# Building the one-hot operands of the neighbour-count matmuls two pieces at a time, in double-buffered pair buffers

A Trainium2 kernel in raw Bass, reviewed for correctness before it was run.

## The reference

~~~python
import numpy as np
import jax
import jax.numpy as jnp
def _softmax(x, axis=-1):
    return jax.nn.softmax(x, axis=axis)
def _gelu(x):
    return jax.nn.gelu(x, approximate=True)
def _silu(x):
    return jax.nn.silu(x)
def _sigmoid(x):
    return jax.nn.sigmoid(x)
def _layernorm(x, axis=-1, eps=1e-05):
    m = jnp.mean(x, axis=axis, keepdims=True)
    v = jnp.var(x, axis=axis, keepdims=True)
    return (x - m) / jnp.sqrt(v + eps)
def _scatter_add(tgt, idx, src, axis=0):
    return tgt.at[idx].add(src)
def _segment_sum(src, seg, n):
    return jax.ops.segment_sum(src, seg, n)
kernel_name = 'mk_gnn_resnorm_d2_gnn_r16_06e600'
def setup_inputs(seed: int=0):
    np.random.seed(seed)
    _w = jnp.asarray
    def _rec_inputs():
        import jax
        import jax.numpy as jnp
        _gk = jax.random.key(seed)
        x = -0.000202 + 1 * jax.random.normal(jax.random.fold_in(_gk, 1), (3125, 128), jnp.float32)
        src = jax.random.randint(jax.random.fold_in(_gk, 2), (100000,), 0, 3125, jnp.int32)
        dst = jax.random.randint(jax.random.fold_in(_gk, 3), (100000,), 0, 3125, jnp.int32)
        _o = jnp.argsort(dst, stable=True)
        src = src[_o]
        dst = dst[_o]
        return (x, src, dst)
    x, src, dst = _rec_inputs()
    def _L0_gnn_setup():
        import jax, jax.numpy as jnp
        import numpy as np
        N_NODES = 3125
        N_EDGES = 50000
        IN_FEATS = 128
        H_FEATS = 128
        def _sage_conv(x, src, dst, W_neigh, W_self, b):
            msg = x[src]
            summed = jax.ops.segment_sum(msg, dst, num_segments=N_NODES)
            deg = jax.ops.segment_sum(jnp.ones((src.shape[0],), x.dtype), dst, num_segments=N_NODES)
            mean = summed / jnp.maximum(deg, 1.0)[:, None]
            return x @ W_self + mean @ W_neigh + b
        key = jax.random.key(seed)
        ks = jax.random.split(key, 8)
        x = jax.random.normal(ks[0], (N_NODES, IN_FEATS), dtype=jnp.float32)
        src = jax.random.randint(ks[1], (N_EDGES,), 0, N_NODES, dtype=jnp.int32)
        dst = jax.random.randint(ks[2], (N_EDGES,), 0, N_NODES, dtype=jnp.int32)
        s1 = 1.0 / np.sqrt(IN_FEATS)
        s2 = 1.0 / np.sqrt(H_FEATS)
        W_self1 = jax.random.normal(ks[3], (IN_FEATS, H_FEATS), dtype=jnp.float32) * s1
        W_neigh1 = jax.random.normal(ks[4], (IN_FEATS, H_FEATS), dtype=jnp.float32) * s1
        b1 = jnp.zeros((H_FEATS,), dtype=jnp.float32)
        W_self2 = jax.random.normal(ks[5], (H_FEATS, H_FEATS), dtype=jnp.float32) * s2
        W_neigh2 = jax.random.normal(ks[6], (H_FEATS, H_FEATS), dtype=jnp.float32) * s2
        b2 = jnp.zeros((H_FEATS,), dtype=jnp.float32)
        return {'x': x, 'src': src, 'dst': dst, 'W_self1': W_self1, 'W_neigh1': W_neigh1, 'b1': b1, 'W_self2': W_self2, 'W_neigh2': W_neigh2, 'b2': b2}
    _L0_gnn_all = _L0_gnn_setup()
    _L0_gnn_in = {k: v for k, v in _L0_gnn_all.items() if k in ('W_self1', 'W_neigh1', 'b1', 'W_self2', 'W_neigh2', 'b2')}
    del _L0_gnn_all
    def _L1_gnn_setup():
        import jax, jax.numpy as jnp
        import numpy as np
        N, E, F = (3125, 50000, 128)
        EPS_VAR = 1e-05
        EPS_LN = 1e-05
        def _layer_norm(x, w, b):
            m = jnp.mean(x, axis=-1, keepdims=True)
            v = jnp.mean((x - m) ** 2, axis=-1, keepdims=True)
            return (x - m) * jax.lax.rsqrt(v + EPS_LN) * w + b
        def _pna_conv(x, src, dst, deg, avg_log, W_pre, b_pre, W_post, b_post, W_lin, b_lin):
            Fin = x.shape[1]
            xi = x @ W_pre[:Fin]
            xj = x @ W_pre[Fin:]
            h = xi[dst] + xj[src] + b_pre
            degc = jnp.maximum(deg, 1.0)[:, None]
            mean = jax.ops.segment_sum(h, dst, N) / degc
            mean_sq = jax.ops.segment_sum(h * h, dst, N) / degc
            std = jnp.sqrt(jax.nn.relu(mean_sq - mean * mean) + EPS_VAR)
            mx = jax.ops.segment_max(h, dst, N)
            mn = jax.ops.segment_min(h, dst, N)
            has_nbr = (deg > 0)[:, None]
            mx = jnp.where(has_nbr, mx, 0.0)
            mn = jnp.where(has_nbr, mn, 0.0)
            agg = jnp.concatenate([mean, mx, mn, std], axis=-1)
            amp = jnp.log(degc + 1.0) / avg_log
            att = avg_log / jnp.log(degc + 1.0)
            out = jnp.concatenate([agg, agg * amp, agg * att], axis=-1)
            out = jnp.concatenate([x, out], axis=-1) @ W_post + b_post
            return out @ W_lin + b_lin
        key = jax.random.key(seed)
        ks = jax.random.split(key, 32)
        d = {}
        d['x'] = jax.random.normal(ks[0], (N, F), jnp.float32)
        d['edge_index'] = jax.random.randint(ks[1], (2, E), 0, N, dtype=jnp.int32)
        ki = 2
        for l in range(2):
            d[f'W_pre{l}'] = 0.05 * jax.random.normal(ks[ki], (2 * F, F), jnp.float32)
            ki += 1
            d[f'b_pre{l}'] = jnp.zeros((F,), jnp.float32)
            d[f'W_post{l}'] = 0.05 * jax.random.normal(ks[ki], (13 * F, F), jnp.float32)
            ki += 1
            d[f'b_post{l}'] = jnp.zeros((F,), jnp.float32)
            d[f'W_lin{l}'] = 0.05 * jax.random.normal(ks[ki], (F, F), jnp.float32)
            ki += 1
            d[f'b_lin{l}'] = jnp.zeros((F,), jnp.float32)
            d[f'ln_w{l}'] = jnp.ones((F,), jnp.float32)
            d[f'ln_b{l}'] = jnp.zeros((F,), jnp.float32)
        return d
    _L1_gnn_all = _L1_gnn_setup()
    _L1_gnn_in = {k: v for k, v in _L1_gnn_all.items() if k in ('W_pre0', 'b_pre0', 'W_post0', 'b_post0', 'W_lin0', 'b_lin0', 'ln_w0', 'ln_b0', 'W_pre1', 'b_pre1', 'W_post1', 'b_post1', 'W_lin1', 'b_lin1', 'ln_w1', 'ln_b1')}
    del _L1_gnn_all
    return {'x': x, 'src': src, 'dst': dst, 'L0_gnn_W_self1': _L0_gnn_in['W_self1'], 'L0_gnn_W_neigh1': _L0_gnn_in['W_neigh1'], 'L0_gnn_b1': _L0_gnn_in['b1'], 'L0_gnn_W_self2': _L0_gnn_in['W_self2'], 'L0_gnn_W_neigh2': _L0_gnn_in['W_neigh2'], 'L0_gnn_b2': _L0_gnn_in['b2'], 'L1_gnn_W_pre0': _L1_gnn_in['W_pre0'], 'L1_gnn_b_pre0': _L1_gnn_in['b_pre0'], 'L1_gnn_W_post0': _L1_gnn_in['W_post0'], 'L1_gnn_b_post0': _L1_gnn_in['b_post0'], 'L1_gnn_W_lin0': _L1_gnn_in['W_lin0'], 'L1_gnn_b_lin0': _L1_gnn_in['b_lin0'], 'L1_gnn_ln_w0': _L1_gnn_in['ln_w0'], 'L1_gnn_ln_b0': _L1_gnn_in['ln_b0'], 'L1_gnn_W_pre1': _L1_gnn_in['W_pre1'], 'L1_gnn_b_pre1': _L1_gnn_in['b_pre1'], 'L1_gnn_W_post1': _L1_gnn_in['W_post1'], 'L1_gnn_b_post1': _L1_gnn_in['b_post1'], 'L1_gnn_W_lin1': _L1_gnn_in['W_lin1'], 'L1_gnn_b_lin1': _L1_gnn_in['b_lin1'], 'L1_gnn_ln_w1': _L1_gnn_in['ln_w1'], 'L1_gnn_ln_b1': _L1_gnn_in['ln_b1']}
def reference(x, src, dst, L0_gnn_W_self1, L0_gnn_W_neigh1, L0_gnn_b1, L0_gnn_W_self2, L0_gnn_W_neigh2, L0_gnn_b2, L1_gnn_W_pre0, L1_gnn_b_pre0, L1_gnn_W_post0, L1_gnn_b_post0, L1_gnn_W_lin0, L1_gnn_b_lin0, L1_gnn_ln_w0, L1_gnn_ln_b0, L1_gnn_W_pre1, L1_gnn_b_pre1, L1_gnn_W_post1, L1_gnn_b_post1, L1_gnn_W_lin1, L1_gnn_b_lin1, L1_gnn_ln_w1, L1_gnn_ln_b1):
    import jax
    import jax.numpy as jnp
    def _L0_gnn_ref(x, src, dst, W_self1, W_neigh1, b1, W_self2, W_neigh2, b2):
        import jax, jax.numpy as jnp
        import numpy as np
        N_NODES = 3125
        N_EDGES = 50000
        IN_FEATS = 128
        H_FEATS = 128
        def _sage_conv(x, src, dst, W_neigh, W_self, b):
            msg = x[src]
            summed = jax.ops.segment_sum(msg, dst, num_segments=N_NODES)
            deg = jax.ops.segment_sum(jnp.ones((src.shape[0],), x.dtype), dst, num_segments=N_NODES)
            mean = summed / jnp.maximum(deg, 1.0)[:, None]
            return x @ W_self + mean @ W_neigh + b
        h = _sage_conv(x, src, dst, W_neigh1, W_self1, b1)
        h = jax.nn.relu(h)
        h = _sage_conv(h, src, dst, W_neigh2, W_self2, b2)
        return h
    def _L1_gnn_ref(x, edge_index, W_pre0, b_pre0, W_post0, b_post0, W_lin0, b_lin0, ln_w0, ln_b0, W_pre1, b_pre1, W_post1, b_post1, W_lin1, b_lin1, ln_w1, ln_b1):
        import jax, jax.numpy as jnp
        import numpy as np
        N, E, F = (3125, 50000, 128)
        EPS_VAR = 1e-05
        EPS_LN = 1e-05
        def _layer_norm(x, w, b):
            m = jnp.mean(x, axis=-1, keepdims=True)
            v = jnp.mean((x - m) ** 2, axis=-1, keepdims=True)
            return (x - m) * jax.lax.rsqrt(v + EPS_LN) * w + b
        def _pna_conv(x, src, dst, deg, avg_log, W_pre, b_pre, W_post, b_post, W_lin, b_lin):
            Fin = x.shape[1]
            xi = x @ W_pre[:Fin]
            xj = x @ W_pre[Fin:]
            h = xi[dst] + xj[src] + b_pre
            degc = jnp.maximum(deg, 1.0)[:, None]
            mean = jax.ops.segment_sum(h, dst, N) / degc
            mean_sq = jax.ops.segment_sum(h * h, dst, N) / degc
            std = jnp.sqrt(jax.nn.relu(mean_sq - mean * mean) + EPS_VAR)
            mx = jax.ops.segment_max(h, dst, N)
            mn = jax.ops.segment_min(h, dst, N)
            has_nbr = (deg > 0)[:, None]
            mx = jnp.where(has_nbr, mx, 0.0)
            mn = jnp.where(has_nbr, mn, 0.0)
            agg = jnp.concatenate([mean, mx, mn, std], axis=-1)
            amp = jnp.log(degc + 1.0) / avg_log
            att = avg_log / jnp.log(degc + 1.0)
            out = jnp.concatenate([agg, agg * amp, agg * att], axis=-1)
            out = jnp.concatenate([x, out], axis=-1) @ W_post + b_post
            return out @ W_lin + b_lin
        src, dst = (edge_index[0], edge_index[1])
        deg = jax.ops.segment_sum(jnp.ones(src.shape, x.dtype), dst, N)
        avg_log = jnp.mean(jnp.log(deg + 1.0))
        h = _pna_conv(x, src, dst, deg, avg_log, W_pre0, b_pre0, W_post0, b_post0, W_lin0, b_lin0)
        h = jax.nn.relu(_layer_norm(h, ln_w0, ln_b0)) + x
        h2 = _pna_conv(h, src, dst, deg, avg_log, W_pre1, b_pre1, W_post1, b_post1, W_lin1, b_lin1)
        h2 = _layer_norm(h2, ln_w1, ln_b1) + h
        return h2
    edge_index = jnp.stack([src, dst])
    x = _layernorm(x + _L0_gnn_ref(x, src, dst, L0_gnn_W_self1, L0_gnn_W_neigh1, L0_gnn_b1, L0_gnn_W_self2, L0_gnn_W_neigh2, L0_gnn_b2), axis=-1)
    x = _layernorm(x + _L1_gnn_ref(x, edge_index, L1_gnn_W_pre0, L1_gnn_b_pre0, L1_gnn_W_post0, L1_gnn_b_post0, L1_gnn_W_lin0, L1_gnn_b_lin0, L1_gnn_ln_w0, L1_gnn_ln_b0, L1_gnn_W_pre1, L1_gnn_b_pre1, L1_gnn_W_post1, L1_gnn_b_post1, L1_gnn_W_lin1, L1_gnn_b_lin1, L1_gnn_ln_w1, L1_gnn_ln_b1), axis=-1)
    return x
_drawn_inputs = setup_inputs
def setup_inputs(seed=0):
    import zlib
    import numpy as np
    out = dict(_drawn_inputs(seed))
    spreads = {'L0_gnn_b1': (0.0, 0.1),
     'L0_gnn_b2': (0.0, 0.1),
     'L1_gnn_b_pre0': (0.0, 0.278),
     'L1_gnn_b_post0': (0.0, 0.436),
     'L1_gnn_b_lin0': (0.0, 0.281),
     'L1_gnn_ln_w0': (1.0, 0.2),
     'L1_gnn_ln_b0': (0.0, 0.1),
     'L1_gnn_b_pre1': (0.0, 0.275),
     'L1_gnn_b_post1': (0.0, 0.582),
     'L1_gnn_b_lin1': (0.0, 0.268),
     'L1_gnn_ln_w1': (1.0, 0.2),
     'L1_gnn_ln_b1': (0.0, 0.1)}
    factors = {}
    for name, (base, spread) in spreads.items():
        noise = np.random.default_rng([zlib.crc32(name.encode()), seed]).standard_normal(out[name].shape)
        drawn = base * np.exp(spread * noise) if base else spread * noise
        out[name] = jnp.asarray(drawn.astype(out[name].dtype))
    for name, factor in factors.items():
        out[name] = (out[name] * factor).astype(out[name].dtype)
    return out
~~~

## The kernel before

This version passed the check below.

Parts that the change does not touch are left out, as marked.

~~~python
import concourse.bass as bass
from concourse import mybir
from contextlib import ExitStack
import itertools
F32 = mybir.dt.float32
I32 = mybir.dt.int32
BF16 = mybir.dt.bfloat16
F16 = mybir.dt.float16
ALU = mybir.AluOpType
ACT = mybir.ActivationFunctionType
AX = mybir.AxisListType
P = 128
F = 128
N = 3125
E = 100000
NB = 125
NT = N // NB
WIN = 7
STEPS = 784
NIT = STEPS // (2 * WIN)
RUN_TAIL = E - (P - 1) * STEPS
SAMPLE = 200
NS = E // SAMPLE
RUN_ROWS = [(0, 112), (112, P - 1)]
NEXT_ROWS = [(0, 112), (112, P - 2)]
NG = 5
GT = NT // NG
BATCHES = [range(0, 18), range(18, NT)]
BIG = 3.0e38
OUT_OF_RANGE = 1.0e6
EPS = 1.0e-5
assert NB * NT == N and STEPS % (2 * WIN) == 0 and P * STEPS >= E and E % SAMPLE == 0 and NG * GT == NT
SLICE = 6
PER_BLOCK = 21
STEP = 3
PIECES = PER_BLOCK // STEP
SPAN = PER_BLOCK * SLICE
WT = 2
CODES = NT * SLICE
WINDOW = WT * P
COLS = -(-NT * PER_BLOCK // P)
TURN_BANKS = [([4, 5, 6], 0), ([4, 5, 6], 1), ([7, 2, 3], 0), ([7, 2, 3], 1), ([4, 5, 6], 0)]
REC = 3
FINISH_AT = {1: [0], 2: [1, 2], 3: [3], 4: [4]}
assert NB <= SPAN <= P and PER_BLOCK % STEP == 0 and PIECES % 2 == 1 and PIECES == NG + 2
assert STEP * CODES <= 512 and CODES < 256 and CODES % 2 == 0 and len(TURN_BANKS) == COLS
REC_PAD = WINDOW
FLAG_FROM = 0.5
HALO = 64
MAX_DEGREE = HALO
REST = 344
LANE = REST + 1
LIST = 416
LEAST = REST // 2
BATCH = 4
NBATCH = REST // BATCH
LANES_RING = 6
ROUND = 1.5 * 2.0 ** 23
FIRST = 256.0
ABSENT = 2.0 ** 100
ZERO_ROW, NEUTRAL_ROW = P * REST, P * REST + 1
assert REST % BATCH == 0 and MAX_DEGREE <= FIRST / 4
SUM_RUN, EXTREME_RUN = [0, 1, 3, 5], [2, 4]
GROUPS = [range(4 * g, min(4 * g + 4, NT)) for g in range(-(-NT // 4))]
PAIRS = (NT + 1) // 2
NSLOT = len(GROUPS) * PAIRS
SELECT_BANKS = [4, 6]
PART = 5
NPART = NT // PART
RING = 3
def slot_group(s):
    return s // PAIRS
def slot_sources(s):
    i = s % PAIRS
    return range(2 * i, min(2 * i + 2, NT))
def part_of(s, a):
    return slot_group(s) * NPART + a // PART
FIRST_USE, LAST_USE = {}, {}
for _s in range(NSLOT):
# ... lines 80 to 82 left out
NPARTS = len(FIRST_USE)
FOLDS = [4, 4, 4, 2]
FOLD_TURNS = [4, 4, 4, 3]
FOLD_SLOT = len(FOLDS) + 1
X_SLOT = FOLD_SLOT + 2
PIECE0, PIECE_END, BACK = 6, NSLOT - 5, 4
AHEAD = [[] for _ in range(NSLOT)]
BEHIND = [[] for _ in range(NSLOT)]
SUM_SLOT, FRONT_SLOT = {}, {}
_left = [(_b, _a) for _b in range(NT) for _a in range(NT)]
for _s in range(PIECE0, PIECE_END):
    _fronts = list(FRONT_SLOT.values())
    _uses, _turns = _s - 2 in _fronts, _s - 1 in _fronts
    _wide = PIECE_END - _s
    _n = min(len(_left), 5 if _uses else -(-(len(_left) - 5 * _wide * NT // 80) * 80 // (_wide * (80 - NT))))
    _n = len(_left) if _s == PIECE_END - 1 else max(_n, min(4, len(_left)))
    _ahead = 0 if _uses else min(_n // 2, 2 if _turns else 4)
# ... lines 100 to 106 left out
AT_FRONT = {s: b for b, s in FRONT_SLOT.items()}
SUMMED = {s: b for b, s in SUM_SLOT.items()}
assert len(SUMMED) == NT
SPLIT_SLOT = {1: 2, 3: 3, 5: 4}
SQUARE_SLOT = {0: 0, 2: 1, 4: 2, 6: 3, 7: 4}
# ... lines 112 to 115 left out
ROWS_TO = NSLOT
_cost = [1.2 * (_s in SPLIT_SLOT or _s in SQUARE_SLOT) + 0.8 * (_s in AT_FRONT) + 1.05 * (_s - BACK in AT_FRONT)
         for _s in range(NSLOT)]
ROWS_AHEAD = [2 if _s < ROWS_TO else 0 for _s in range(NSLOT)]
ROWS_BEHIND = [0] * NSLOT
# ... lines 121 to 124 left out
SCANNED = [range(_at[_s], _at[_s + 1]) for _s in range(NSLOT)]
ROW_SLOT = {_i: _s for _s in range(NSLOT) for _i in SCANNED[_s]}
TURNED_IN = [[] for _ in range(NSLOT)]
# ... lines 128 to 132 left out
SUM, EXTREME = 0, 1
DENSE = ["sage0", "sage1", "pre0", "pre1"]
ITEMS = {"sage0": 2, "sage1": 2, "pre0": 1, "pre1": 1}
ITEM_BASE = {d: 1 + NG * sum(ITEMS[c] for c in DENSE[:i]) for i, d in enumerate(DENSE)}
EVAC = {"sage0": 1, "sage1": 1, "pre0": 0, "pre1": 0}
EVAC_BASE = {d: 1 + NG * sum(EVAC[c] for c in DENSE[:i]) for i, d in enumerate(DENSE)}
def first_root(l, g):
    return NG + g if l == 0 else 2 * NG + 2 * g
def second_root(g):
    return 2 * NG + 2 * g + 1
W_SAGE, W_PRE, W_LIN, W_POST = [0, 2], [4, 6], [8, 9], [10, 10]
W_X = 23
NW = 26
V_B, V_BPRE, V_BPOST, V_BLIN, V_LNW, V_LNB = [0, 1], [2, 7], [3, 8], [4, 9], [5, 10], [6, 11]
NV = 12
SLOT = [0, 1, 2, 1, 2]
PRE = GT
SCAN0 = 4 * WIN
def gnn_kernel(nc, x, src, dst, w_self1, w_neigh1, b1, w_self2, w_neigh2, b2,
# ... lines 152 to 154 left out
    with ctx:
        def sb(name, shape, dt=F32):
            return ctx.enter_context(nc.sbuf_tensor(name, shape, dt))
        def sem(name):
            return ctx.enter_context(nc.semaphore(name))
        tables = [nc.dram_tensor(f"table{i}", [NT * P, F], F32).ap() for i in range(3)]
        history = nc.dram_tensor("history", [P * STEPS + 1, 2 * F], F32).ap()
        rest_history = nc.dram_tensor("rest_history", [P * REST + 2, 2 * F], F32).ap()
        records = nc.dram_tensor("records", [(P * STEPS + REC_PAD) * REC], F32).ap()
        counts = nc.dram_tensor("counts", [NT, P, NT * P], BF16).ap()
        picks = nc.dram_tensor("picks", [NT, P, NT * P], BF16).ap()
        rest_rows = nc.dram_tensor("rest_rows", [P * STEPS, 1], I32).ap()
        rest_lists = nc.dram_tensor("rest_lists", [P * LIST + 4 * P, 1], I32).ap()
        saved_idx = nc.dram_tensor("saved_idx", [P, STEPS + 2 * WIN], I32).ap()
        saved_neg = nc.dram_tensor("saved_neg", [P, STEPS], F32).ap()
        fill_rows = nc.dram_tensor("fill_rows", [2, 3 * F], BF16).ap()
        x_plus_h = nc.dram_tensor("x_plus_h", [P, NT * F], F32).ap()
        spill = nc.dram_tensor("spill", [P, NT * 2 * F], F32).ap()
        X = sb("X", [P, NT, F])
        H = sb("H", [P, NT, F])
        C = sb("C", [P, NT, F])
        Y = sb("Y", [P, NT, F])
        MS = sb("MS", [P, 2, NT, F])
        MEAN, STD = MS[:, 0], MS[:, 1]
        big = sb("big", [P, NT * 3 * F])
        XS = big[:].bitcast(BF16).rearrange("p (a c f) -> p a c f", c=3, f=2 * F)
        EXT = big[:, 0:NT * 2 * F].rearrange("p (a f) -> p a f", f=2 * F)
        A = sb("A", [P, 2, NT, P], BF16)
        S = sb("S", [P, RING * 4 * PART * P], BF16)
        pick = S[:].rearrange("p (r b a d) -> p r b a d", r=RING, b=4, a=PART)
        picked = S[:, 0:2 * NT * P].rearrange("p (s q) -> p s q", s=2)
        scanned = sb("scanned", [P, max(2 * WIN * 3 * F, LANES_RING * BATCH * 2 * F)])
        lanes = scanned[:, 0:LANES_RING * BATCH * 2 * F].rearrange("p (r s f) -> p r s f", r=LANES_RING, s=BATCH)
        rowsf = scanned[:]
        rows = rowsf[:, 0:2 * WIN * F].rearrange("p (w s f) -> p w s f", w=2, s=WIN)
        histf = rowsf[:, 2 * WIN * F:2 * WIN * 3 * F]
        hist = histf.rearrange("p (w s f) -> p w s f", w=2, s=WIN)
        accs = sb("accs", [P, 2 * 2 * 512])
        top = accs[:, 0:1024].rearrange("p (h n) -> p h n", h=2)
        low = accs[:, 1024:2048].rearrange("p (h n) -> p h n", h=2)
        idx = accs[:].bitcast(I32)[:, 0:STEPS + 2 * WIN]
        neg = accs[:, STEPS + 2 * WIN:2 * STEPS + 2 * WIN]
        o = 2 * STEPS + 2 * WIN
        later = accs[:, o:o + STEPS // 2].bitcast(F16)
        assert o + STEPS // 2 <= 2048
        rest_idx = sb("rest_idx", [P, REST], I32)
        rest_neg = sb("rest_neg", [P, REST])
        operands_t = sb("operands_t", [P, 8, F])
        operands, operandsT = operands_t[:, 0:4], operands_t[:, 4:8]
        absent = operands_t[0:1, 2:5].rearrange("p a f -> p (a f)").bitcast(BF16)
        stage = sb("stage", [P, 2, WIN], I32)
        weights = sb("weights", [P, NW, F])
# ... lines 207 to 217 left out
        tiny = sb("tiny", [P, 48])
        slices = sb("slices", [P, 4 * COLS])
        stats = sb("stats", [P, 2, GT, 2])
        icol = sb("icol", [P, 5, NT], I32)
        fixI = sb("fixI", [P, 2], I32)
        flagI = sb("flagI", [1, 1], I32)
        lhs = rowsf[:, 0:2 * GT * P].rearrange("p (a b) -> p a b", a=2)
        lhs_ext = rowsf[:, 0:3 * 2 * P].rearrange("p (a b) -> p a b", a=3)
        staged = rowsf[:, 9 * P:9 * P + 2 * GT * F].rearrange("p (s t f) -> p s t f", s=2, f=F)
        o = 9 * P + 2 * GT * F
        bn = rowsf[:, o:o + 2 * GT * 6].rearrange("p (t c) -> p t c", c=6)
        squares = MS[:].rearrange("p m a f -> p (m a f)")[:, 0:2 * WIN * F]\
            .rearrange("p (w s f) -> p w s f", w=2, s=WIN)
        keep = A[:].rearrange("p s a d -> p (s a d)").bitcast(F32)[:, 0:STEPS]
        PT = STEP * WT
        hot_s = histf[:, 0:PT * P].bitcast(BF16).rearrange("p (h c t) -> p h c t", h=2, t=PT)
        o = PT * P
        plain_s = histf[:, o:o + PT * P].bitcast(BF16).rearrange("p (h c t) -> p h c t", h=2, t=PT)
        o += PT * P
        hot_c = histf[:, o:o + PT * CODES].bitcast(BF16).rearrange("p (h t c) -> p h t c", h=2, c=CODES)
        o += PT * CODES
        iota_c = histf[:, o:o + CODES // 2].bitcast(BF16)
        o += CODES // 2
        assert o <= 2 * WIN * 2 * F
        shift = rowsf[:, 0:P]
        wrap = rowsf[:, P:2 * P]
        o = 2 * P
        jcodeI = rowsf.bitcast(I32)[:, o:o + CODES]
        o += CODES
        sliceI = rowsf.bitcast(I32)[:, o:o + COLS]
        o += COLS
        slice_base = rowsf[:, o:o + NT * PER_BLOCK]
        o += NT * PER_BLOCK
        iota_s = rowsf[:, o:o + P * PT // 2].bitcast(F16).rearrange("p (c t) -> p c t", t=PT)
        o += P * PT // 2
        upper = rowsf[:, o:o + P]
        o += P
        assert o <= 2 * WIN * F
        hf, cf, yf = (t[:].rearrange("p a b -> p (a b)") for t in (H, C, Y))
        msf = MS[:].rearrange("p m a f -> p (m a f)")
        stdf = STD.rearrange("p a f -> p (a f)")
        WIDE = HALO + STEPS
        dstI = hf.bitcast(I32)[:, 0:WIDE + 1]
        ints1 = hf.bitcast(I32)[:, WIDE + 8:2 * WIDE + 8]
        kposI = hf.bitcast(I32)[:, 2 * WIDE + 8:2 * WIDE + STEPS + 8]
        jsliceI = hf.bitcast(I32)[:, 2 * WIDE + STEPS + 8:2 * WIDE + STEPS + 8 + NT * PER_BLOCK]
        dstF = cf[:, 0:WIDE + 1]
        kpos = cf[:, WIDE + 1:WIDE + 1 + STEPS]
        restart = cf[:, WIDE + 1 + STEPS:WIDE + 1 + 2 * STEPS]
        ends = stdf[:, 0:STEPS]
        x_rest = hf[:, 2 * WIDE + STEPS + 8:2 * WIDE + STEPS + 8 + GT * F].rearrange("p (a f) -> p a f", f=F)
        assert WIDE + 1 + 2 * STEPS <= NT * F and 2 * WIDE + STEPS + 8 + GT * F <= NT * F
        n = NT * PER_BLOCK * WT
        codes = hf[:, 0:n].bitcast(BF16).rearrange("p (s t u) -> p s t u", t=WT, u=2)
        lows = hf[:, n:n + n // 2].bitcast(F16).rearrange("p (s t) -> p s t", t=WT)
        heavy = hf[:, n + n // 2:2 * n].bitcast(BF16).rearrange("p (s t) -> p s t", t=WT)
        sf = S[:].bitcast(F32)
        aligned = sf[:, 0:COLS * WINDOW * REC].rearrange("p (j q) -> p j q", j=COLS)
        assert COLS * WINDOW * REC <= RING * 2 * PART * P and n % 2 == 0
        srcI = sf.bitcast(I32)[:, 0:WIDE]
        srcF = sf[:, WIDE:2 * WIDE]
        highF = sf[:, 2 * WIDE:3 * WIDE]
        assert 3 * WIDE <= RING * 2 * PART * P
        pos, same, extra = (big[:, i * WIDE:(i + 1) * WIDE] for i in range(3))
        bits, seen, taken = (big[:].bitcast(I32)[:, i * WIDE:(i + 1) * WIDE] for i in range(3, 6))
        assert 6 * WIDE <= NT * 3 * F and NT == 25
        sampI = msf.bitcast(I32)[0:1, 0:NS]
        sampF = msf[0:1, NS:2 * NS]
# ... lines 286 to 288 left out
        wchunks = msf.bitcast(I32)[:, o:o + COLS * SAMPLE].rearrange("p (j k) -> p j k", k=SAMPLE)
        assert o + COLS * SAMPLE <= 2 * NT * F
        assert COLS * NS % 2 == 0 and NS // 2 >= SAMPLE
        wjunk = yf[:, 0:COLS * NS // 2].bitcast(F16).rearrange("p (j k) -> p j k", k=NS)
        wjunk2 = yf[:, 0:COLS * SAMPLE].rearrange("p (j k) -> p j k", k=SAMPLE)
# ... lines 294 to 328 left out
        ps = ctx.enter_context(nc.psum_tensor("ps", [P, 8, 512], F32))
# ... lines 330 to 397 left out
        class ScanSems:
            def __init__(self, name, partial=True, looped=True):
                ring = 2 if looped else LANES_RING
                self.landed = [sem(name + f"landed{r}") for r in range(ring)]
# ... lines 402 to 469 left out
        def _(sp):
# ... lines 471 to 511 left out
            def store_history(r):
                z = general
                sp.wait_ge(z.start, r + 1)
                with sp.Fori(0, NIT) as it:
                    for w in range(2):
                        sp.wait_ge(z.scan_ops, it * (4 * WIN) + (SCAN0 + 2 * WIN * (2 * NIT * r + w + 1)))
                        sp.dma_start(hist_general[:, bass.ds((it * 2 + w) * (WIN * 2 * F), WIN * 2 * F)],
                                     histf[:, w * WIN * 2 * F:(w + 1) * WIN * 2 * F]).then_inc(z.stored[w], 16)
            def load_part(l, n):
                g, q = n // NPART, n % NPART
# ... lines 522 to 530 left out
            def main_scan(l):
# ... lines 532 to 534 left out
                for s in range(NSLOT):
                    for n in loads.get(s, ()):
                        load_part(l, n)
                    for i in SCANNED[s]:
# ... lines 539 to 542 left out
                        r = n % LANES_RING
                        sp.wait_ge(main.scan_ops, BATCH * (n + 1))
                        sp.dma_start(hist_rest[:, k * BATCH * 2 * F:(k + 1) * BATCH * 2 * F],
                                     lanes[:, r].rearrange("p s f -> p (s f)")).then_inc(main.stored[r], 16)
# ... lines 547 to 602 left out
        def _(act):
# ... lines 604 to 654 left out
            def take_sums(k, b, bank, width):
# ... lines 656 to 659 left out
                else:
                    nc.scalar.copy(msf[:, bass.ds(b * F, F)], acc[:, bank, 0:F])
                    nc.scalar.copy(msf[:, bass.ds(b * F + NT * F, F)], acc[:, bank, F:2 * F])\
                        .then_inc(sums_out, 1)
            def finish_part(b, slot, q):
                if q == 0:
                    act.wait_ge(picks_made, b + 1)
# ... lines 667 to 669 left out
                if q == 0:
                    act.dma_start(picks_v[:, bass.ds(b, 1), :].rearrange("p b q -> p (b q)"), picked[:, slot])\
                        .then_inc(a_stored[slot], 16)
                if q == NG - 1:
                    act.wait_ge(counts_made, b * NG + NG)
                    act.dma_start(counts_v[:, bass.ds(b, 1), :].rearrange("p b q -> p (b q)"), a)\
                        .then_inc(a_stored[slot], 16)
            def make_block(b, slot, first=False):
                act.wait_ge(summed, b + 1)
                act.wait_ge(a_stored[slot], (b - slot) * 16 + 16)
                for j in range(PIECES):
                    act.wait_ge(tallied, b * PIECES + (j + 3))
                    nc.scalar.activation(A[:, slot, :, j * STEP * SLICE:(j + 1) * STEP * SLICE],
                                         acc[:, (slot + j) % 2, 0:STEP * CODES].rearrange("p (d a) -> p a d", a=NT),
# ... lines 684 to 687 left out
                if not first:
                    take_sums(0, b - 1, 2 + 1 - slot, F)
            def load_block(b, slot):
                act.dma_start(A[:, slot].rearrange("p a d -> p (a d)"),
                              counts_v[:, bass.ds(b, 1), :].rearrange("p b q -> p (b q)")).then_inc(a_in[slot], 16)
            def sums(k, width):
                act.wait_ge(parts_ready, k + 1)
# ... lines 695 to 768 left out
            def negate(l, k):
                n = l * NBATCH + k
                r = n % LANES_RING
                act.wait_ge(main.landed[r], 16 * BATCH * ring_uses(r, n + 1))
                nc.scalar.activation(lanes[:, r, :, F:2 * F], lanes[:, r, :, 0:F], ACT.Copy, scale=-1.0)\
                    .then_inc(negated, 1)
# ... lines 775 to 845 left out
        def _(pool):
# ... lines 847 to 853 left out
            nc.gpsimd.iota(kposI, pattern=[[1, STEPS]], base=0, channel_multiplier=0).then_inc(consts, 1)
            nc.gpsimd.iota(jcodeI, pattern=[[1, CODES]], base=0, channel_multiplier=0).then_inc(consts, 1)
            nc.gpsimd.iota(jsliceI.rearrange("p (b j) -> p b j", j=PER_BLOCK),
                           pattern=[[NB * NT, NT], [CODES, PER_BLOCK]], base=0,
# ... lines 858 to 888 left out
            for j in range(COLS):
                nc.gpsimd.indirect_dma_start(
                    out=aligned[:, j, :], out_offset=None, in_=windows,
                    in_offset=bass.IndirectOffsetOnAxis(ap=wstartI[:, j:j + 1], axis=0)).then_inc(aligned_in[min(j, 1)], 16)
            gather_chunks(1)
            nc.gpsimd.memset(upper, 1.0).then_inc(upper_made, 1)
# ... lines 895 to 897 left out
            def finish_scan(z, g, stored, table, runs, first_end, node_ends):
                for w in range(len(z.stored)):
                    pool.wait_ge(z.stored[w], stored[w])
                nc.gpsimd.indirect_dma_start(
                    out=fix[:, 0, :], out_offset=None, in_=table,
                    in_offset=bass.IndirectOffsetOnAxis(ap=first_end, axis=0),
                    bounds_check=runs - 1, oob_is_err=False).then_inc(z.first_in, 16)
                pool.wait_ge(z.fixed, g + 1)
                nc.gpsimd.indirect_dma_start(
                    out=table, out_offset=bass.IndirectOffsetOnAxis(ap=first_end, axis=0),
                    in_=fix[:, 1, :], in_offset=None,
                    bounds_check=runs - 1, oob_is_err=False).then_inc(z.fix_out, 16)
                pool.wait_ge(z.fix_out, 16 * (g + 1))
                for b in range(NT):
# ... lines 912 to 928 left out
            def gather_rest(l):
                pool.wait_ge(main.start, l + 1)
                for k in range(NBATCH):
# ... lines 932 to 935 left out
                    if n >= LANES_RING - 1:
                        pool.wait_ge(main.scan_ops, BATCH * (n - LANES_RING + 1) + 1)
                    for s in range(BATCH):
                        i = k * BATCH + s
# ... lines 940 to 979 left out
        def _(pe):
            pe.sem_inc(product, 1)
            pe.sem_inc(tallied, 2)
            pe.sem_inc(summed, 2)
            pe.sem_inc(ext_product, PRE)
            pe.wait_ge(consts, 10)
            pe.wait_ge(pe_go, 1)
            nc.tensor.matmul(acc[:, 0, 0:NS], ones[0:1, :], sampF, start=True, stop=True).then_inc(small_mm, 1)
            def add_block(k, b, bank, slot, width, a0, a1):
                if a0 == 0:
                    pe.wait_ge(sums_out, b + (NT * k + 1))
                for a in range(a0, a1):
                    for c in range(3):
                        m = nc.tensor.matmul(acc[:, bank, 0:width], A[0:NB, slot, a, :], XS[0:NB, a, c, 0:width],
                                             start=a == 0 and c == 0, stop=a == NT - 1 and c == 2)
                if a1 == NT:
                    m.then_inc(summed, 1)
            def turn_windows(i):
                banks, half = TURN_BANKS[i]
                pe.wait_ge(aligned_in[min(i, 1)], 16 * (COLS - 1) if i else 16)
                for c in range(REC):
                    for t in range(WT):
                        o = (half * WT + t) * P
                        m = nc.tensor.transpose(ps[:, banks[c], o:o + P],
                                                aligned[:, i].rearrange("p (n k) -> p k n", k=WT * REC)[:, t * REC + c],
                                                ident[:])
                m.then_inc(aligned_turned, 1)
            def make_block(b, slot, first=False):
                for j in range(PIECES):
                    pe.wait_ge(onehots, b * (2 * PIECES) + (2 * j + 3))
                    pe.wait_ge(counted, b * PIECES + (j + 1))
                    h = (slot + j) % 2
                    for t in range(PT):
                        at = t // WT * CODES
                        m = nc.tensor.matmul(acc[:, h, at:at + CODES], hot_s[:, h, :, t],
                                             hot_c[:, h, t],
                                             start=t % WT == 0, stop=t % WT == WT - 1)
                    m.then_inc(tallied, 1)
                    if first and 0 < j < COLS:
                        turn_windows(j)
                    if not first and j > 1:
                        pe.wait_ge(counts_made, b * NG + (j - 1 - NG))
                        add_block(0, b - 1, 3 - slot, 1 - slot, F, (j - 2) * GT, (j - 1) * GT)
            turn_windows(0)
            make_block(0, 0, first=True)
            pe.wait_ge(pe_go, 2)
            nc.tensor.matmul(turn_u[:, 0:NT], shift, LE, start=True, stop=False)
            nc.tensor.matmul(turn_u[:, 1:NT], wrap, LE[:, 0:NT - 1], start=False, stop=True)\
                .then_inc(small_mm, 1)
            pe.wait_ge(pe_go, 3)
            nc.tensor.matmul(turn_u[:, 0:1], ones[0:NB], tiny[0:NB, 0:1], start=True, stop=True)
            nc.tensor.matmul(turn_u[:, 1:2], ones[:], tiny[:, 1:2], start=True, stop=True)
            nc.tensor.matmul(turn_u[:, 2:3], ones[:], run_count, start=True, stop=True)\
                .then_inc(small_mm, 1)
            pe.wait_ge(parts_ready, 1)
            with pe.Fori(0, NT // 2) as i:
                make_block(i * 2 + 1, 1)
                make_block(i * 2 + 2, 0)
            pe.wait_ge(counts_made, NT * NG)
            add_block(0, NT - 1, 2, 0, F, 0, NT)
            pe.wait_ge(pe_go, 4)
            nc.tensor.matmul(acc[:, 3, 0:P], tiny[:, 4:5].to_broadcast([P, P]), ident[:],
                             start=True, stop=True)
            pe.wait_ge(upper_made, 2)
            nc.tensor.matmul(acc[:, 3, P:2 * P], run_count.to_broadcast([P, P]), upper,
                             start=True, stop=True).then_inc(small_mm, 1)
            pe.wait_ge(weights_in, 16 * 24)
            def sums(k, width):
                pe.wait_ge(parts_ready, k + 1)
                def block(b, s):
                    pe.wait_ge(a_in[s], (b - s) * 8 + 16 * (1 + (k - 1) * ((NT + 1 - s) // 2)))
                    add_block(k, b, s, s, width, 0, NT)
                with pe.Fori(0, NT // 2) as i:
                    block(i * 2, 0)
                    block(i * 2 + 1, 1)
                block(NT - 1, 0)
            def carries(z, g, scanned_all):
                pe.wait_ge(z.scan_ops, scanned_all)
                tail = lanes[:, ((g + 1) * NBATCH - 1) % LANES_RING, BATCH - 1] if z is main else hist[:, 1, WIN - 1]
                for h in range(2):
                    t = nc.tensor.transpose(turn[:, h, 0:P], tail[:, h * F:(h + 1) * F], ident[:])
# ... lines 1061 to 1071 left out
            def three(at):
                return weights[:, at:at + 3, :].rearrange("p a f -> p (a f)")
            def use_operands(l, b):
                z, w = main, W_POST[l]
                pe.wait_ge(z.partial, b + (NT * l + 1))
                nc.tensor.matmul(acc[:, 2, 0:3 * F], x_turned[:, b, :], three(W_X), start=True, stop=False)
                pe.wait_ge(z.part_copied, b + (NT * l + 2))
                nc.tensor.matmul(acc[:, 2, 0:3 * F], operandsT[:, 0], three(w + 1), start=False, stop=False)
                nc.tensor.matmul(acc[:, 2, 0:3 * F], operandsT[:, 1], three(w + 10), start=False, stop=True)\
                    .then_inc(z.part_product, 1)
            def use_all_operands(l, b):
# ... lines 1083 to 1085 left out
                for q, at in ((0, w + 1), (1, W_X), (2, w + 10)):
                    nc.tensor.matmul(acc[:, 2, 0:3 * F], operandsT[:, q], three(at), start=q == 0, stop=False)
                nc.tensor.matmul(acc[:, 2, 0:F], operandsT[:, 3], weights[:, w, :], start=False, stop=True)\
                    .then_inc(z.part_product, 1)
            def select(l, s):
# ... lines 1091 to 1269 left out
        def _(dve):
# ... lines 1271 to 1403 left out
            dve.wait_ge(act_did, 3)
            link(v.memset(A[:, :, :, SPAN:P], 0.0))
            link(v.memset(plain_s[:, :, NB:NB + 2, :], -1.0))
            link(v.memset(plain_s[:, :, NB + 2:P, :], 0.0))
            def mark_runs():
                link(v.tensor_tensor(restart, dstF[:, HALO:WIDE], dstF[:, HALO - 1:WIDE - 1], ALU.not_equal))
# ... lines 1410 to 1415 left out
                dve.sem_inc(runs_marked, 1)
                link(v.tensor_scalar(inner, inner, 0.0, None, ALU.is_equal))
                link(v.tensor_scalar(tiny[:, 28:29], fresh, -1.0, 1.0, ALU.mult, ALU.add))
                link(v.tensor_tensor(whole, inner, tiny[:, 28:29], ALU.mult))
                dve.sem_inc(pe_go, 1)
                link(v.tensor_scalar(ends, ends, -OUT_OF_RANGE, OUT_OF_RANGE, ALU.mult, ALU.add))
                link(v.tensor_tensor(kpos, kpos, ends, ALU.add))
                link(v.tensor_reduce(kfirst, kpos, AX.X, ALU.min))
                link(v.scalar_tensor_tensor(run_first, fresh, OUT_OF_RANGE, kfirst, ALU.mult, ALU.add))
                link(v.tensor_scalar(base, NODE[:, 0:1], float(STEPS), None, ALU.mult))
# ... lines 1426 to 1431 left out
                link(v.tensor_copy(ends_up_to, acc[:, 3, P:2 * P]))
            def pick_first(b, slot):
                dve.wait_ge(counted, b * PIECES + (PIECES + 2))
                v.tensor_scalar(picked[:, slot], A[:, slot].rearrange("p a d -> p (a d)"), limit[:], None,
                                ALU.is_lt).then_inc(picks_made, 1)
            def take_windows(i):
                banks, half = TURN_BANKS[i]
                dve.wait_ge(aligned_turned, COLS if i else 1)
                n = min(P, NT * PER_BLOCK - i * P)
                o = half * WT * P
                got = [ps[:, bank, o:o + WT * P].rearrange("p (t s) -> p t s", t=WT)[:, :, 0:n] for bank in banks]
                link(v.tensor_tensor(codes[:, i * P:i * P + n].rearrange("p s t u -> p t s u"),
                                     got[0].unsqueeze(3).to_broadcast([P, WT, n, 2]),
                                     slice_base[:, i * P:i * P + n].unsqueeze(1).unsqueeze(3)
                                     .to_broadcast([P, WT, n, 2]), ALU.subtract))
                link(v.tensor_copy(lows[:, i * P:i * P + n].rearrange("p s t -> p t s"), got[1]))
                link(v.tensor_copy(heavy[:, i * P:i * P + n].rearrange("p s t -> p t s"), got[2]))
            def by_step(t, n):
                return t[:, STEP * n:STEP * (n + 1)].rearrange("p j t -> p (j t)")
            def make_step(b, slot, j):
                n, h = b * PIECES + j, (slot + j) % 2
                dve.wait_ge(tallied, n + 1)
                v.tensor_tensor(plain_s[:, h, 0:NB], iota_s[:, 0:NB],
                                by_step(lows, n).unsqueeze(1).to_broadcast([P, NB, PT]), ALU.is_equal)\
                    .then_inc(marked, 1)
                v.tensor_tensor(hot_c[:, h].rearrange("p t (c u) -> p t c u", u=2),
                                iota_c.rearrange("p (c u) -> p c u", u=2).unsqueeze(1)
                                .to_broadcast([P, PT, CODES // 2, 2]),
                                codes[:, STEP * n:STEP * (n + 1)].rearrange("p j t u -> p (j t) u").unsqueeze(2)
                                .to_broadcast([P, PT, CODES // 2, 2]), ALU.is_equal).then_inc(onehots, 1)
                dve.wait_ge(marked, n + 1)
                v.tensor_tensor(hot_s[:, h], plain_s[:, h],
                                by_step(heavy, n).unsqueeze(1).to_broadcast([P, P, PT]), ALU.mult)\
                    .then_inc(onehots, 1)
            take_windows(0)
            for j in range(PIECES):
                make_step(0, 0, j)
            for i in range(1, COLS):
                take_windows(i)
            for g in range(3, NG):
                x_parts(g)
            dve.sem_inc(parts_ready, 1)
            dve.wait_ge(act_did, 4)
            link(v.tensor_scalar(CNT, CNT, 0.5, SAMPLE / 2, ALU.mult, ALU.add))
            link(v.scalar_tensor_tensor(LE, CHUNK, float(SAMPLE), CNT, ALU.mult, ALU.add))
            dve.sem_inc(pe_go, 1)
            over = tiny[:, 1:2]
            last = codes[:, :, WT - 1, 0]
            link(v.tensor_scalar(full, last, 0.0, None, ALU.is_ge))
            link(v.scalar_tensor_tensor(full, last, float(CODES), full, ALU.is_lt, ALU.mult))
            link(v.tensor_reduce(over, full, AX.X, ALU.max))
            link(v.tensor_scalar(tiny[:, 36:37], NODE[:, 0:1], P - 1.0, None, ALU.is_equal))
            link(v.tensor_tensor(over, over, tiny[:, 36:37], ALU.mult))
            dve.wait_ge(small_mm, 2)
# ... lines 1486 to 1491 left out
            few, inner_run = tiny[:, 37:38], tiny[:, 45:46]
            link(v.tensor_reduce(few, M0, AX.X, ALU.min))
            link(v.tensor_scalar(inner_run, NODE[:, 0:1], NB - 0.5, None, ALU.is_lt))
            link(v.scalar_tensor_tensor(few, few, 0.5, inner_run, ALU.is_lt, ALU.mult))
# ... lines 1496 to 1512 left out
            link(v.tensor_scalar(DEGC, DEGC, 1.0, None, ALU.add))
            dve.sem_inc(act_ask, 1)
            link(v.tensor_scalar(M0, M0, 1.0, None, ALU.add))
            dve.sem_inc(act_ask, 1)
            dve.wait_ge(act_did, 6)
            link(v.tensor_reduce(tiny[:, 0:1], LOG1, AX.X, ALU.add))
            dve.sem_inc(pe_go, 1)
            dve.wait_ge(small_mm, 3)
            avg, ravg = tiny[:, 6:7], tiny[:, 7:8]
            link(v.tensor_scalar(avg, turn_u[:, 0:1], 1.0 / N, None, ALU.mult))
            full_lanes = tiny[0:1, 46:47]
            link(v.tensor_scalar(full_lanes, turn_u[0:1, 2:3], P * REST + 0.5, None, ALU.is_ge))
            link(v.scalar_tensor_tensor(full_lanes, turn_u[0:1, 1:2], FLAG_FROM, full_lanes, ALU.is_ge, ALU.max))
            link(v.tensor_copy(flagI[:], full_lanes))
            dve.sem_inc(flag_ready, 1)
            for b in range(1, NT):
                for j in range(PIECES):
                    make_step(b, b % 2, j)
                    if j == 1:
                        pick_first(b - 1, 1 - b % 2)
            pick_first(NT - 1, 0)
            link(v.reciprocal(ravg, avg))
            link(v.tensor_scalar(AMP, LOGD, ravg, None, ALU.mult))
            link(v.reciprocal(ATT, LOGD))
            link(v.tensor_scalar(ATT, ATT, avg, None, ALU.mult))
            mark_runs()
            dve.wait_ge(weights_in, 16 * 24)
            dve.wait_ge(sums_out, NT + 2)
            def tile(t, b):
                return t.rearrange("p a f -> p (a f)")[:, bass.ds(b * F, F)]
            def tiles(t, g):
                return t.rearrange("p a f -> p (a f)")[:, bass.ds(g * (GT * F), GT * F)]\
                    .rearrange("p (a f) -> p a f", f=F)
            def front(z, l, b):
                dve.wait_ge(z.means, b + (NT * l + 1))
# ... lines 1548 to 1553 left out
            def combine(u, bank, b, add, step):
# ... lines 1555 to 1557 left out
                step(v.scalar_tensor_tensor(u, acc[:, bank, 2 * F:3 * F], ATT[:, bass.ds(b, 1)], u,
                                            ALU.mult, ALU.add))
            def take_apart(t, rest, g, at, cast=True):
                t, rest = t[0:NB], rest[0:NB]
                p0, p1, p2 = (XS.rearrange("p a c f -> p (a c f)")[0:NB, bass.ds(g * (GT * 6 * F), GT * 6 * F)]
# ... lines 1563 to 1569 left out
            def square_parts(g):
                take_apart(tiles(STD, g), tiles(MEAN, g), g, F, cast=False)
            def split_rows(l, g):
                dve.wait_ge(first_casts, 2 * (NG * l + g + 1))
                take_apart(tiles(Y[:], g), tiles(MEAN, g), g, 0, cast=False)
                dve.sem_inc(y_parts, 1)
            def back(z, l, b):
# ... lines 1577 to 1583 left out
                dve.sem_inc(z.partial, 1)
            def open_scan(z, looped=True, before=None):
                link(v.memset(hist[:, 1, WIN - 1, :] if looped else before, 0.0))
                if looped:
# ... lines 1588 to 1803 left out
            general_sums(1)
            def result(g, mark, need, first=False):
                dve.wait_ge(product, g * ITEMS["sage1"] + (ITEM_BASE["sage1"] + ITEMS["sage1"]))
                y = tiles(Y[:], g)
# ... lines 1808 to 1917 left out
            def post(l):
                bt = NT * l
                def merge(b, t, mark, need):
# ... lines 1921 to 1923 left out
                    v.scalar_tensor_tensor(lhs_ext[:, SLOT[t], P:2 * P], turn[:, b % 2, P:2 * P], -1.0,
                                           extreme_low[l][:, b, :], ALU.mult, ALU.min).then_inc(merged, 1)
                def tile_step(b, t, j, mark, need):
                    if b is not None:
# ... lines 1928 to 2021 left out
_INS = ['x', 'src', 'dst', 'L0_gnn_W_self1', 'L0_gnn_W_neigh1', 'L0_gnn_b1', 'L0_gnn_W_self2', 'L0_gnn_W_neigh2',
# ... lines 2023 to 2025 left out
def kernel(**inputs):
# ... lines 2027 to 2031 left out
    for name in _INS:
        a = np.ascontiguousarray(inputs[name])
        arrays[f"in_{name}"] = a
        args.append(nc.dram_tensor(f"in_{name}", a.shape, mybir.dt.from_np(a.dtype), kind="ExternalInput").ap())
    out = nc.dram_tensor("out", (N, F), F32, kind="ExternalOutput").ap()
# ... lines 2037 to 2039 left out
~~~

## The change

The count matrices are built piece by piece. VectorE makes one-hot operands from `codes`, `lows` and `heavy`, TensorE multiplies them, and ScalarE evacuates the product. This version lets each VectorE instruction cover two consecutive pieces, halving the number of one-hot instructions and their fixed cost. `hot_s` and `hot_c` gain a pair dimension `m` so that VectorE can fill one pair while TensorE reads the other. They spill into the part of `scanned` past `histf`, and the TensorE loop is unrolled by four blocks so that buffer indices stay static.

~~~diff
--- before.py
+++ after.py
@@ -41,9 +41,9 @@
 COLS = -(-NT * PER_BLOCK // P)
 TURN_BANKS = [([4, 5, 6], 0), ([4, 5, 6], 1), ([7, 2, 3], 0), ([7, 2, 3], 1), ([4, 5, 6], 0)]
 REC = 3
 FINISH_AT = {1: [0], 2: [1, 2], 3: [3], 4: [4]}
-assert NB <= SPAN <= P and PER_BLOCK % STEP == 0 and PIECES % 2 == 1 and PIECES == NG + 2
+assert NB <= SPAN <= P and PER_BLOCK % STEP == 0 and PIECES % 2 == 1 and PIECES == NG + 2 and NT % 4 == 1
 assert STEP * CODES <= 512 and CODES < 256 and CODES % 2 == 0 and len(TURN_BANKS) == COLS
 REC_PAD = WINDOW
 FLAG_FROM = 0.5
 HALO = 64
@@ -187,8 +187,9 @@
         lanes = scanned[:, 0:LANES_RING * BATCH * 2 * F].rearrange("p (r s f) -> p r s f", r=LANES_RING, s=BATCH)
         rowsf = scanned[:]
         rows = rowsf[:, 0:2 * WIN * F].rearrange("p (w s f) -> p w s f", w=2, s=WIN)
         histf = rowsf[:, 2 * WIN * F:2 * WIN * 3 * F]
+        hotf = rowsf[:, 2 * WIN * F:]
         hist = histf.rearrange("p (w s f) -> p w s f", w=2, s=WIN)
         accs = sb("accs", [P, 2 * 2 * 512])
         top = accs[:, 0:1024].rearrange("p (h n) -> p h n", h=2)
         low = accs[:, 1024:2048].rearrange("p (h n) -> p h n", h=2)
@@ -229,17 +230,17 @@
         squares = MS[:].rearrange("p m a f -> p (m a f)")[:, 0:2 * WIN * F]\
             .rearrange("p (w s f) -> p w s f", w=2, s=WIN)
         keep = A[:].rearrange("p s a d -> p (s a d)").bitcast(F32)[:, 0:STEPS]
         PT = STEP * WT
-        hot_s = histf[:, 0:PT * P].bitcast(BF16).rearrange("p (h c t) -> p h c t", h=2, t=PT)
-        o = PT * P
-        plain_s = histf[:, o:o + PT * P].bitcast(BF16).rearrange("p (h c t) -> p h c t", h=2, t=PT)
+        hot_s = hotf[:, 0:2 * PT * P].bitcast(BF16).rearrange("p (m h c t) -> p m h c t", m=2, h=2, t=PT)
+        o = 2 * PT * P
+        plain_s = hotf[:, o:o + PT * P].bitcast(BF16).rearrange("p (h c t) -> p h c t", h=2, t=PT)
         o += PT * P
-        hot_c = histf[:, o:o + PT * CODES].bitcast(BF16).rearrange("p (h t c) -> p h t c", h=2, c=CODES)
-        o += PT * CODES
-        iota_c = histf[:, o:o + CODES // 2].bitcast(BF16)
+        hot_c = hotf[:, o:o + 2 * PT * CODES].bitcast(BF16).rearrange("p (m h t c) -> p m h t c", m=2, h=2, c=CODES)
+        o += 2 * PT * CODES
+        iota_c = hotf[:, o:o + CODES // 2].bitcast(BF16)
         o += CODES // 2
-        assert o <= 2 * WIN * 2 * F
+        assert o <= LANES_RING * BATCH * 2 * F - 2 * WIN * F
         shift = rowsf[:, 0:P]
         wrap = rowsf[:, P:2 * P]
         o = 2 * P
         jcodeI = rowsf.bitcast(I32)[:, o:o + CODES]
@@ -1003,26 +1004,26 @@
                         m = nc.tensor.transpose(ps[:, banks[c], o:o + P],
                                                 aligned[:, i].rearrange("p (n k) -> p k n", k=WT * REC)[:, t * REC + c],
                                                 ident[:])
                 m.then_inc(aligned_turned, 1)
-            def make_block(b, slot, first=False):
+            def make_block(b, at_step, slot, first=False):
                 for j in range(PIECES):
-                    pe.wait_ge(onehots, b * (2 * PIECES) + (2 * j + 3))
+                    pair, h = (at_step + j) // 2, (at_step + j) % 2
+                    pe.wait_ge(onehots, b * PIECES + (2 * pair + 3 - at_step))
                     pe.wait_ge(counted, b * PIECES + (j + 1))
-                    h = (slot + j) % 2
                     for t in range(PT):
                         at = t // WT * CODES
-                        m = nc.tensor.matmul(acc[:, h, at:at + CODES], hot_s[:, h, :, t],
-                                             hot_c[:, h, t],
+                        m = nc.tensor.matmul(acc[:, h, at:at + CODES], hot_s[:, pair % 2, h, :, t],
+                                             hot_c[:, pair % 2, h, t],
                                              start=t % WT == 0, stop=t % WT == WT - 1)
                     m.then_inc(tallied, 1)
                     if first and 0 < j < COLS:
                         turn_windows(j)
                     if not first and j > 1:
                         pe.wait_ge(counts_made, b * NG + (j - 1 - NG))
                         add_block(0, b - 1, 3 - slot, 1 - slot, F, (j - 2) * GT, (j - 1) * GT)
             turn_windows(0)
-            make_block(0, 0, first=True)
+            make_block(0, 0, 0, first=True)
             pe.wait_ge(pe_go, 2)
             nc.tensor.matmul(turn_u[:, 0:NT], shift, LE, start=True, stop=False)
             nc.tensor.matmul(turn_u[:, 1:NT], wrap, LE[:, 0:NT - 1], start=False, stop=True)\
                 .then_inc(small_mm, 1)
@@ -1031,11 +1032,11 @@
             nc.tensor.matmul(turn_u[:, 1:2], ones[:], tiny[:, 1:2], start=True, stop=True)
             nc.tensor.matmul(turn_u[:, 2:3], ones[:], run_count, start=True, stop=True)\
                 .then_inc(small_mm, 1)
             pe.wait_ge(parts_ready, 1)
-            with pe.Fori(0, NT // 2) as i:
-                make_block(i * 2 + 1, 1)
-                make_block(i * 2 + 2, 0)
+            with pe.Fori(0, NT // 4) as i:
+                for k in range(1, 5):
+                    make_block(i * 4 + k, k * PIECES, k % 2)
             pe.wait_ge(counts_made, NT * NG)
             add_block(0, NT - 1, 2, 0, F, 0, NT)
             pe.wait_ge(pe_go, 4)
             nc.tensor.matmul(acc[:, 3, 0:P], tiny[:, 4:5].to_broadcast([P, P]), ident[:],
@@ -1445,28 +1446,32 @@
                                      slice_base[:, i * P:i * P + n].unsqueeze(1).unsqueeze(3)
                                      .to_broadcast([P, WT, n, 2]), ALU.subtract))
                 link(v.tensor_copy(lows[:, i * P:i * P + n].rearrange("p s t -> p t s"), got[1]))
                 link(v.tensor_copy(heavy[:, i * P:i * P + n].rearrange("p s t -> p t s"), got[2]))
-            def by_step(t, n):
-                return t[:, STEP * n:STEP * (n + 1)].rearrange("p j t -> p (j t)")
-            def make_step(b, slot, j):
-                n, h = b * PIECES + j, (slot + j) % 2
-                dve.wait_ge(tallied, n + 1)
-                v.tensor_tensor(plain_s[:, h, 0:NB], iota_s[:, 0:NB],
-                                by_step(lows, n).unsqueeze(1).to_broadcast([P, NB, PT]), ALU.is_equal)\
-                    .then_inc(marked, 1)
-                v.tensor_tensor(hot_c[:, h].rearrange("p t (c u) -> p t c u", u=2),
+            def by_half(t, n, halves):
+                return t[:, STEP * n:STEP * (n + halves)].rearrange("p (h j) t -> p h (j t)", h=halves)
+            def make_pair(pair):
+                n, m = 2 * pair, pair % 2
+                halves = min(2, NT * PIECES - n)
+                dve.wait_ge(tallied, n)
+                if pair:
+                    dve.wait_ge(onehots, 2 * pair + 1)
+                v.tensor_tensor(plain_s[:, 0:halves, 0:NB],
+                                iota_s[:, 0:NB].unsqueeze(1).to_broadcast([P, halves, NB, PT]),
+                                by_half(lows, n, halves).unsqueeze(2).to_broadcast([P, halves, NB, PT]),
+                                ALU.is_equal).then_inc(marked, 1)
+                v.tensor_tensor(hot_c[:, m, 0:halves].rearrange("p h t (c u) -> p (h t) c u", u=2),
                                 iota_c.rearrange("p (c u) -> p c u", u=2).unsqueeze(1)
-                                .to_broadcast([P, PT, CODES // 2, 2]),
-                                codes[:, STEP * n:STEP * (n + 1)].rearrange("p j t u -> p (j t) u").unsqueeze(2)
-                                .to_broadcast([P, PT, CODES // 2, 2]), ALU.is_equal).then_inc(onehots, 1)
-                dve.wait_ge(marked, n + 1)
-                v.tensor_tensor(hot_s[:, h], plain_s[:, h],
-                                by_step(heavy, n).unsqueeze(1).to_broadcast([P, P, PT]), ALU.mult)\
+                                .to_broadcast([P, halves * PT, CODES // 2, 2]),
+                                codes[:, STEP * n:STEP * (n + halves)].rearrange("p j t u -> p (j t) u").unsqueeze(2)
+                                .to_broadcast([P, halves * PT, CODES // 2, 2]), ALU.is_equal).then_inc(onehots, 1)
+                dve.wait_ge(marked, pair + 1)
+                v.tensor_tensor(hot_s[:, m, 0:halves], plain_s[:, 0:halves],
+                                by_half(heavy, n, halves).unsqueeze(2).to_broadcast([P, halves, P, PT]), ALU.mult)\
                     .then_inc(onehots, 1)
             take_windows(0)
-            for j in range(PIECES):
-                make_step(0, 0, j)
+            for pair in range(-(-PIECES // 2)):
+                make_pair(pair)
             for i in range(1, COLS):
                 take_windows(i)
             for g in range(3, NG):
                 x_parts(g)
@@ -1524,13 +1529,13 @@
             link(v.tensor_scalar(full_lanes, turn_u[0:1, 2:3], P * REST + 0.5, None, ALU.is_ge))
             link(v.scalar_tensor_tensor(full_lanes, turn_u[0:1, 1:2], FLAG_FROM, full_lanes, ALU.is_ge, ALU.max))
             link(v.tensor_copy(flagI[:], full_lanes))
             dve.sem_inc(flag_ready, 1)
-            for b in range(1, NT):
-                for j in range(PIECES):
-                    make_step(b, b % 2, j)
-                    if j == 1:
-                        pick_first(b - 1, 1 - b % 2)
+            for pair in range(-(-PIECES // 2), -(-NT * PIECES // 2)):
+                make_pair(pair)
+                b, j = divmod(2 * pair + 1, PIECES)
+                if j in (1, 2):
+                    pick_first(b - 1, 1 - b % 2)
             pick_first(NT - 1, 0)
             link(v.reciprocal(ravg, avg))
             link(v.tensor_scalar(AMP, LOGD, ravg, None, ALU.mult))
             link(v.reciprocal(ATT, LOGD))
~~~

## The check

The check is the build for the chip, then a run in the instruction-level simulator with its race detector on. The run must end, and the outputs must be finite and agree with the reference within bounds. The ways it can end:

A. it passes
B. a data race: two accesses to the same memory (SBUF, PSUM or DRAM) that nothing orders, a PSUM bank conflict among them
C. a semaphore race: a wait that different increments can meet, or an increment or clear that is not ordered with a wait and can change what the wait sees
D. deadlock or hang: instructions wait on each other for ever, whether the build finds the cycle, the simulator stops, or the run times out
E. NaN or inf turns up in an output or on the way
F. wrong values: finite, but they differ from the reference by more than the check allows
G. a read of memory that was never written or still holds another tile's data, or an access out of bounds
H. the build refuses the kernel: no space, an operand or instruction that the hardware rules do not allow, or a check of the builder such as low-precision accumulation
I. the chip stops the program with an error

## The review, before the run

**Space.** `scanned` holds max(5376, 6144) = 6144 floats, so `hotf` has 4352. `hot_s` takes 1536, `plain_s` 768, `hot_c` 1800 and `iota_c` 75, which makes 4179, and the assert holds. The constants in `rowsf` end at 1448, below 1792. The extension covers columns 5376 to 5971. Of the views shown, only `lanes` reaches there. Its gathers wait for `main.start`, and VectorE first passes `dve.wait_ge(sums_out, NT + 2)`.

**`onehots`.** The old PE wait was 2n+3 against two increments per step, so one initial credit exists outside the visible lines. After pair p the count is 2p+3. For b = 4i+k, the new PE wait `b * PIECES + (2 * pair + 3 - at_step)` is 28i + 2·pair + 3, and the global pair is 14i + pair, so it matches. The last wait is 168 + 9 = 177, and 88 pairs give 1 + 176 = 177. The offset 14i is even, so `pair % 2` is right on every trip. 28i is also even, so `h` equals ScalarE's `(slot + j) % 2`.

**Reuse of `hot_s` and `hot_c`.** `dve.wait_ge(tallied, n)` with n = 2·pair and a credit of two means that pieces up to 2·pair−3 are done. That is all of pair−2, the previous user of `m`. Pair 0 waits for zero, which is trivially true.

**Reuse of `plain_s`.** It is single-buffered now. `dve.wait_ge(onehots, 2 * pair + 1)` holds the overwrite until the previous multiply has finished. The multiply waits for `marked` at pair+1, with one increment per pair. Rows 125 to 127 keep their linked memsets in both halves.

**Odd tail.** Pair 87 starts at n = 174, so `halves` is 1. It reads slices 522 to 524 of 525, and PE reads only half 0.

**Piece 7.** Pair 3 now makes piece 7, the first of block 1, before `take_windows(1)`. It reads slices 21 to 23, which `take_windows(0)` filled (0 to 127). Pair 5 reuses that buffer only at `tallied` ≥ 10, after piece 7.

PE can now run piece 7 right after the third `small_mm`, while VectorE still reads `turn_u`. Piece 7 writes `acc[:, 1]`, and its `counted` wait covers piece 5. This would be a bank conflict only if `turn_u` lay in bank 1. Its placement is not shown. The name and `TURN_BANKS`, which avoids banks 0 and 1, point elsewhere. This is the place that deserves the least trust.

**`pick_first`.** For each b from 1 to 24, exactly one of pieces 7b+1 and 7b+2 is odd, so `j in (1, 2)` fires once per b. The first is pair 4 (9 = 7+2) and the last is pair 84 (169 = 168+1). Pair 87 gives 175, so j = 0 and nothing fires. Slot `1 - b % 2` is the previous block's.

**Deadlock.** The pair before a pick needs pieces only up to 7b−2. The pick needs block b−1 evacuated, whose last pair is already issued. ScalarE's wait for `picks_made` comes after piece 1 of block b, and PE's `counts_made` wait comes after piece 2, so no cycle forms.

**Turn windows.** `turn_windows(1)` follows piece 1, which waits for pair 0, after the linked `take_windows(0)`. The reuse of banks 4 to 6 by window 4 is ordered in the same way.

**Shapes.** All operands have at most three free dimensions, as the old `hot_c` instruction had. `(h t)` merges because h steps 900 and t steps 150. `by_half` maps half h to piece 2·pair+h. Dtypes are unchanged, and the matmul operands keep their strides.

**Loop.** Six trips of four blocks cover b = 1 to 24. The body holds more register-valued waits, a small build risk. Both calls of the PE `make_block` have the new signature.

**Numerics.** The same 0/1 values and weights enter the same matmuls in the same order.

A 88%, B 4%, C 1%, D 2%, E 1%, F 1%, G 1%, H 2%, I 0%.

Forecast: A.

## The result

The version passed the check. It also gave the right result on a Trainium2 chip.

## Which parts matter

Each of these was run through the same check:

- the change without its part at lines 45 to 45 (from `assert NB <= SPAN <= P and PER_BLOCK % STEP == 0 and PIECES % 2 == 1 a`) of the kernel before: passed the check
- the change without its part at lines 1449 to 1532 (from `def by_step(t, n):`) of the kernel before: was refused by the build ("ValueError: Input dims and shape must have the same length. input_dims = [["p"], ["t"], ["c", "u"]], input_shape = [128, 2, 6, 150] /   line 2038, in kernel: gnn_kernel(nc, *args, out) /   line 1270, in gnn_kernel: @block.vector")

## Why

The version passed with the race detector on, and it gave the right result on a chip. What follows says what holds each risky place. Every slip named below is not run.

**Filling one pair while TensorE reads another.** `pe.sem_inc(tallied, 2)` gives a credit of two. So `dve.wait_ge(tallied, n)` with n = 2·pair is met once pieces 0 to 2·pair−3 are multiplied. That is the whole of pair−2, the last user of the same `m`. A wait one lower would leave out piece 2·pair−3, and VectorE could overwrite operands that TensorE still reads.

**The single `plain_s`.** It has no `m` dimension, so the `tallied` wait does not protect it: that wait proves only pair−2. The order comes from the new line `dve.wait_ge(onehots, 2 * pair + 1)`. The count reaches that value when both increments of pair−1 have arrived, the multiply's included. Without the line, no wait would order the next `is_equal` after the multiply's read of `plain_s`, except where linked instructions stand between the two pairs, as between pairs 3 and 4. In the other direction, `dve.wait_ge(marked, pair + 1)` makes the multiply wait for the compare. The Trainium skill, "VectorE: DVE Perf Modes", says that program order does not make a read after a write safe between two consecutive VectorE instructions, and that one instruction in between removed the stale read where it was measured. Here the `hot_c` compare stands in between; the wait gives an order that does not lean on that.

**TensorE's wait.** One initial increment of `onehots` lies in left-out lines; the old wait 2n+3 implies it. After global pair p the count is 2p+3. With b = 4i+k, `b * PIECES + (2 * pair + 3 - at_step)` is 28i + 2·pair + 3, and the global pair is 14i + pair, so the two agree. The last wait is 177, and 88 pairs give 1 + 176 = 177.

**The unroll by four.** Four blocks are 28 pieces, or 14 pairs. Both are even, so the static `pair % 2` and `h` stay right on every trip. Two blocks would be 7 pairs, and `m` would be wrong on every other trip. `NT % 4 == 1` makes six trips of four cover blocks 1 to 24. The run without that assert passed, so it is only a guard.

**The picks.** Piece 1 of block b ends a pair when b is even and begins one when b is odd. `j in (1, 2)` therefore fires once for each b from 1 to 24. With `j == 1` alone the twelve odd blocks would get no pick there, and ScalarE's `act.wait_ge(picks_made, b + 1)` would be starved.

**The tail and the early piece.** `halves = min(2, NT * PIECES - n)` is 1 for pair 87, which stays inside the 525 slices. Pair 3 now makes piece 7 early, from slices 21 to 23, and `take_windows(0)` has filled slices 0 to 127.

**Space.** The buffers end at 4179 of `hotf`'s 4352 columns, which the assert checks.

**The second partial run.** Leaving out the VectorE part was refused while the kernel was built. The old `hot_c[:, h].rearrange("p t (c u) -> p t c u", u=2)` met the shape [128, 2, 6, 150]. This shows that the new layout needs the new VectorE code; it tests none of the semaphore counts.

**Not settled by the lines shown.** The bank of `turn_u` and the increments of `main.start` are in left-out lines. TensorE may now write piece 7 to `acc[:, 1]` while VectorE still reads `turn_u`, and only the clean runs speak for that place.

## On a chip

The Trainium skill, "PSUM — Partial Sum Buffer", says that two engines on one bank and quadrant at the same time raise an error, and that a colliding read mostly returns wrong data. The check counts a PSUM bank conflict among the data races, and it passed. The chip run agrees with that for the runs made: the result was right. Nothing shown measures whether the pairing made the kernel faster.

## The review in hindsight

The forecast was right. The deciding step was to count the semaphores of the one-hot pipeline with their starting credits: `tallied` with two, `onehots` with one, `marked` with none shown. That showed that `tallied` alone protects `hot_s` and `hot_c`, and that `plain_s` needs its own wait on `onehots`. Checking that 14i is even, for `pair % 2`, and that 28i is even, for `h`, closed the question of the static buffer indices over the loop trips. Counting which of 7b+1 and 7b+2 is odd closed the picks.

The increments of `main.start`, on which its space argument leans, are not shown. The softest spot is the place it named itself. It argued that `turn_u` is probably not in bank 1 from its name and from `TURN_BANKS`, which avoids banks 0 and 1. Neither fixes where `turn_u` lies, and the definition is in left-out lines. The review said so and kept 4% for a race, and the passing check gave no sign of a conflict there. The way it found the place was sound: it asked what piece 7 may now overtake, since its operands are made in pair 3, before VectorE's reads of `turn_u`.

## What to carry to other kernels

When one instruction begins to cover two steps, count every semaphore again in the new unit, starting credits included, and ask for each buffer which wait protects it. A scratch buffer that was not doubled is not covered by a wait that reaches back two pairs, so find the wait that orders its reuse. When a static buffer index sits inside a hardware loop, check that the steps in one trip are a whole number of turns of the buffer ring. Where an odd number of steps is grouped in pairs, trace the last half pair, each event tied to a step number, and the work that now starts earlier than before.
